# A change to a kernel

A Trainium2 kernel in raw Bass for eight cores. Each change is traced through the code before it is run; then its result is given, and at the end why.

## The inputs

From the reference program:

~~~python
kernel_name = 'mk_macaron_d1_jaxref_r8_2299a0'
~~~

The reference program's inputs, by name, type and shape, before any split over the cores:

~~~text
L0_attn_x: float32 [4, 1024, 128]
L0_attn_Wq: float32 [128, 128]
L0_attn_bq: float32 [128]
L0_attn_Wk: float32 [128, 128]
L0_attn_bk: float32 [128]
L0_attn_Wv: float32 [128, 128]
L0_attn_bv: float32 [128]
L0_attn_Wo: float32 [128, 128]
L0_attn_bo: float32 [128]
L0_ffn_Wg: float32 [128, 8]
L0_ffn_bg: float32 [8]
L0_ffn_W1: float32 [8, 128, 512]
L0_ffn_b1: float32 [8, 512]
L0_ffn_W2: float32 [8, 512, 128]
L0_ffn_b2: float32 [8, 128]
~~~

## The kernel

This version passes the check below. Parts that the changes do not touch are left out, as marked.

~~~python
from contextlib import ExitStack
import numpy as np
import concourse.bass as bass
import concourse.mybir as mybir
F32 = mybir.dt.float32
F32R = mybir.dt.float32r
U32 = mybir.dt.uint32
ALU = mybir.AluOpType
ACT = mybir.ActivationFunctionType
AX = mybir.AxisListType
P = 128
D = 128
B, S = 4, 1024
CORES = 8
CORES_PER_SEQ = CORES // B
OWN = S // CORES_PER_SEQ
TILES = S // P
EPS = 1e-5
E = 8
F = 512
HC = F // P
CH = 512
CT = CH // P
W_RING = 4
H_RING = 2
C_RING = 4
SPLIT_AHEAD = 3
GATE_AT = 1
BIASES = E * HC + E
BUSY_FFN = 5, 12
BUSY_LOGITS, BUSY_HIDDEN = 3, 2
BUSY = {("max", 0, 2): 5, ("turn_xn",): 6, ("max", 0, 4): 2, ("max", 0, 5): 4, ("place", 0): 6, ("turn_max",): 2}
BUSY |= {("max", 1, n): 1 for n in range(8)}
BUSY_DEN = 13
OWN_FIRST = 2
UNIT = 2
LAG = 2
H, DH = 16, 8
HG = 4
G = H // HG
SLOT = P // HG
ROWS = SLOT // DH
PARTS = ROWS - 1
SUM_ROW = 1
KT = S // P
QT = OWN // P
HALF = 512
PAIR = 2
RING = 7
QUERY, KEY, QUERY_SWAPPED, KEY_SWAPPED, VALUE = range(5)
MATS = 5
ATT_LOADS = 5 + G
SCALE = 1.0 / float(np.sqrt(DH))
C_ID, C_IOTA = 0, P
C_MB2 = P + CT * E
C_SLOT = C_MB2 + 1
C_END = C_SLOT + HG
def wait(eng, sem, n):
    if n > 0:
        eng.wait_ge(sem, n)
def three_pass(pe, out, lhs, rhs, start, stop, passes=range(3)):
    pairs = ((0, 0), (1, 0), (0, 1))
    for n in passes:
        a, b = pairs[n]
        ins = pe.matmul(out, lhs[a], rhs[b], start=start and n == 0, stop=stop and n == len(pairs) - 1)
    return ins
class Scope:
    def __init__(self, nc, ctx, tag):
        self.nc, self.ctx, self.tag = nc, ctx, tag
    def sb(self, name, shape, dt=F32):
        return self.ctx.enter_context(self.nc.sbuf_tensor(f"{self.tag}_{name}", shape, dt))
    def psum(self, name, shape):
        return self.ctx.enter_context(self.nc.psum_tensor(f"{self.tag}_{name}", shape, F32))
    def sem(self, name):
        return self.ctx.enter_context(self.nc.semaphore(f"{self.tag}_{name}"))
# ... lines 76 to 86 left out
        self.ones_row = k.sb("ones_row", [1, P])
# ... lines 88 to 90 left out
        self.xn_t = self.turned[:, 0:2, :]
# ... lines 92 to 95 left out
        self.xn_others = self.region[:, 3 * F:4 * F]
        self.att_w_raw = self.region[:, (W_RING // 2) * 2 * F:][:, 0:MATS * D].rearrange("p (m d) -> p m d", m=MATS)
        self.att_w = [k.sb(f"att_w_{p}", [P, MATS, D], F32R) for p in ("hi", "lo")]
        self.wo = k.sb("wo", [P, G, D])
        self.b_qk = k.sb("b_qk", [P, MATS])
        self.b_v = k.sb("b_v", [1, D])
# ... lines 102 to 130 left out
def part(h):
    return slice(h * OWN, (h + 1) * OWN)
def att_statistics(dve, kept, h):
    base = 2 * QT * h
    for t in range(QT):
        at = slice(h * OWN + t * P, h * OWN + (t + 1) * P)
        dve.bn_stats(kept.att_stats[:, t, :], kept.x_all[:, at]).then_inc(kept.ln_step, 1)
    dve.wait_ge(kept.ln_step, base + QT)
    for t in range(QT):
        dve.bn_aggr(kept.att_mean_var[:, t, :], kept.att_stats[:, t, :]).then_inc(kept.ln_step, 1)
    dve.wait_ge(kept.ln_step, base + 2 * QT)
    dve.tensor_scalar(kept.att_var_eps[:, :], kept.att_mean_var[:, :, 1], EPS, None, ALU.add).then_inc(kept.var_ready, 1)
def att_root(pool, kept, h):
    pool.wait_ge(kept.var_ready, h + 1)
    pool.tensor_tensor(kept.att_rstd[:, :], kept.att_var_eps[:, :], kept.half_power[:, :], ALU.pow).then_inc(kept.rstd_ready, 1)
def att_normalise(dve, kept, h):
    dve.wait_ge(kept.rstd_ready, h + 1)
    for t in range(QT):
        at = slice(h * OWN + t * P, h * OWN + (t + 1) * P)
        dve.tensor_scalar(kept.xn[:, t, :], kept.x_all[:, at], kept.att_mean_var[:, t, 0:1],
                          kept.att_rstd[:, t:t + 1], ALU.subtract, ALU.mult).then_inc(kept.xn_ready, 1)
def project(pe, kept, out, m, h):
    if h == 1:
        return pe.matmul(out, kept.att_w_raw[:, m, :], kept.xn_others, start=True, stop=True)
    return three_pass(pe, out, [w[:, m, :] for w in kept.att_w], [kept.xn_t[:, p, part(h)] for p in range(2)], True, True)
# ... lines 156 to 158 left out
    for table, (out, bank, w) in enumerate(((a, made, m), (b, swapped, m + 2))):
# ... lines 160 to 169 left out
def keep_busy(pe, out, left, right, n):
    for _ in range(n):
        pe.matmul(out, left, right, start=True, stop=True)
def slot_rows(kept, n):
    return kept.cst[:, C_SLOT:C_SLOT + HG].unsqueeze(2).to_broadcast([P, HG, n])
def fill_spread(pool, kept):
    pool.memset(kept.spread[:, :].bitcast(F32), 0.0).then_inc(kept.spread_filled, 1)
    pool.wait_ge(kept.spread_filled, 1)
    out = kept.spread[:, ROWS:].rearrange("p (j c) -> p j c", j=HG)[:, :, 0:SLOT:ROWS]
    pool.tensor_copy(out, kept.ident[:, 0:HG * DH].rearrange("p (j d) -> p j d", j=HG)).then_inc(kept.spread_filled, 1)
def spread(kept, j, r):
    return kept.spread[:, j * P + ROWS - r:(j + 1) * P + ROWS - r]
def place_queries(sp, kept, out, g, done):
    rows = slice(g * P // ROWS, (g + 1) * P // ROWS)
    for r, p in enumerate((kept.high, kept.high, kept.low)):
        sp.dma_start(out[r::ROWS, :].bitcast(F32), p[QUERY][rows, :].bitcast(F32)).then_inc(done, 16)
def place_keys(sp, kept, out, g, j, h, done, low_waited=None):
    rows = slice((g * HG + j) * DH, (g * HG + j + 1) * DH)
    for r, p in ((0, kept.high), (2, kept.high), (1, kept.low)):
        if p is kept.low and low_waited is not None:
            sp.wait_ge(*low_waited)
        sp.dma_start(out[j * SLOT + r:(j + 1) * SLOT:ROWS, j, :].bitcast(F32),
                     p[KEY][rows, part(h)].bitcast(F32)).then_inc(done, 16)
def ffn_phase(nc, tag, kept, n_tokens, ffn, first, c_dram, out_dram):
    NCH = n_tokens // CH
    LAST = NCH * E - 1
    x_all, ident, w_hi, w_lo, xn_t = kept.x_all, kept.ident, kept.w_hi, kept.w_lo, kept.xn_t
    iota = kept.cst[:, C_IOTA:C_IOTA + CT * E].rearrange("p (t e) -> p t e", e=E)
    with ExitStack() as ctx:
# ... lines 199 to 232 left out
        def own_pair(n):
            return h_ps[:, 2 * n:2 * n + 2, :]
# ... lines 235 to 271 left out
        LOADS = 4
        FILLED = 4 * first
# ... lines 274 to 278 left out
        def t_use(what, k):
            return t_uses.index((what, k))
        UNITS = HC // UNIT
        def unit(n):
            return slice(n * UNIT, (n + 1) * UNIT)
        def added(i):
            k, e = divmod(i, E)
            return k * (E - 1) + e
        def tokens(k):
            return slice(k * CH, (k + 1) * CH)
        def bodies(body):
            for k in range(NCH):
                body(k, first_chunk=k == 0, last=k == NCH - 1)
# ... lines 292 to 294 left out
            def store_rows(k):
                sp.wait_ge(t_drained, t_use("gate", k - 1) + 1)
                sp.dma_start(c_dram[k], c_rows[:, :]).then_inc(c_stored, 16)
                sp.wait_ge(c_stored, 16 * (k + 1))
            def widen(i):
                k, e = divmod(i, E)
                if i >= C_RING:
                    sp.wait_ge(y_scaled, i - C_RING + 1)
                sp.dma_start(c_wide[:, i % C_RING, :], c_dram[k][e, :].partition_broadcast(P)).then_inc(c_copied[i % C_RING], 16)
# ... lines 304 to 361 left out
            def root(k):
                pool.wait_ge(var_ready, k + 1)
                pool.tensor_tensor(rstd[:, :], var_eps[:, :], kept.half_power[:, :], ALU.pow).then_inc(rstd_ready, 1)
            def exponential(k):
                pool.wait_ge(shift_ready, 2 * (k + 1))
                pool.tensor_tensor(e_logit[:, :, :], kept.e_base[:, :, :], shifted[:, :, :], ALU.pow).then_inc(exp_ready, 1)
# ... lines 368 to 379 left out
            def step(ins):
                ins.then_inc(dve_step, 1)
                steps[0] += 1
            def settled():
                dve.wait_ge(dve_step, steps[0])
            def layernorm_stats(k):
                for t in range(CT):
                    step(dve.bn_stats(stats[:, t, :], x_all[:, k * CH + t * P:k * CH + (t + 1) * P]))
                settled()
                for t in range(CT):
                    step(dve.bn_aggr(mean_var[:, t, :], stats[:, t, :]))
                settled()
                dve.tensor_scalar(var_eps[:, :], mean_var[:, :, 1], EPS, None, ALU.add).then_inc(var_ready, 1)
            def layernorm_apply(k):
                dve.wait_ge(rstd_ready, k + 1)
                for t in range(CT):
                    dve.tensor_scalar(xn[:, t, :], x_all[:, k * CH + t * P:k * CH + (t + 1) * P], mean_var[:, t, 0:1],
                                      rstd[:, t:t + 1], ALU.subtract, ALU.mult).then_inc(xn_ready, 1)
            def transposed_low(k):
                dve.wait_ge(xhi_ready, k + 1)
                dve.tensor_tensor(xn_t[:, 1, tokens(k)], xn_whole[:, :], xn_t[:, 0, tokens(k)].bitcast(F32),
                                  ALU.subtract).then_inc(xlo_ready, 1)
            def wide(ap, n=E):
                return ap.unsqueeze(2).to_broadcast([P, CT, n])
            def gate_shift(k):
                dve.wait_ge(g_filled, k + 1)
                for t in range(CT):
                    step(dve.max(top[:, t, :], g_ps[:, t, :]))
                settled()
                dve.tensor_tensor(shifted[:, :, 0:E], g_ps[:, :, :], wide(top[:, :, 0]), ALU.subtract).then_inc(shift_ready, 1)
                dve.tensor_tensor(shifted[:, :, E], top[:, :, 1], top[:, :, 0], ALU.subtract).then_inc(shift_ready, 1)
            def gate_places(k):
                for t in range(CT):
                    step(dve.max_index(top_at[:, t, :], top[:, t, :], g_ps[:, t, :]))
                settled()
                dve.tensor_copy(top_atf[:, :, :], top_at[:, :, 0:2]).then_inc(logit_read, 1)
                dve.wait_ge(logit_read, k + 1)
                step(dve.tensor_tensor(hit[:, :, :, :], iota.unsqueeze(2).to_broadcast([P, CT, 2, E]),
                                       top_atf[:, :, :].unsqueeze(3).to_broadcast([P, CT, 2, E]), ALU.is_equal))
            def gate_weights(k):
                dve.wait_ge(exp_ready, k + 1)
                settled()
                step(dve.tensor_reduce(e_sum[:, :], e_logit[:, :, 0:E], AX.X, ALU.add))
                step(dve.tensor_scalar(e_two[:, :], e_logit[:, :, E], 1.0, None, ALU.add))
                step(dve.tensor_tensor(second_part[:, :, :], hit[:, :, 1, :], wide(e_logit[:, :, E]), ALU.mult))
                settled()
                step(dve.scalar_tensor_tensor(denominator[:, :], e_sum[:, :], 1e-8, e_two[:, :], ALU.mult, ALU.add))
                step(dve.tensor_tensor(numerator[:, :, :], hit[:, :, 0, :], second_part[:, :, :], ALU.add))
                settled()
                step(dve.reciprocal(reciprocal[:, :], denominator[:, :]))
                settled()
            def gate_combine(k):
                dve.tensor_tensor(comb[:, :, :], numerator[:, :, :], wide(reciprocal[:, :]), ALU.mult).then_inc(comb_ready, 1)
            def scale_result(i):
                k, e = divmod(i, E)
                dve.wait_ge(c_copied[i % C_RING], 16 * (i // C_RING + 1))
                dve.wait_ge(w2_done, i + 1)
                out = y_sum[:, k, :] if e == 0 else y_part[:, i % 2, :]
                dve.scalar_tensor_tensor(out, y_ps[:, i % 2, :], kept.b_col[:, E * HC + e:E * HC + e + 1],
                                         c_wide[:, i % C_RING, :], ALU.add, ALU.mult).then_inc(y_scaled, 1)
            def sum_result(i):
                k, e = divmod(i, E)
                if e == 0:
                    return
                dve.wait_ge(y_scaled, i + 1)
                wait(dve, y_added, added(i - 1))
                dve.tensor_tensor(y_sum[:, k, :], y_sum[:, k, :], y_part[:, i % 2, :], ALU.add).then_inc(y_added, 1)
            def hidden_low(i, n):
                dve.wait_ge(hi_ready, UNITS * i + (n + 1))
                wait(dve, w2_done, i - 1)
                c = unit(n)
                dve.tensor_tensor(h_lo[:, i % 2, c], h[:, i % H_RING, c], h_hi[:, i % 2, c].bitcast(F32),
                                  ALU.subtract).then_inc(lo_ready, 1)
            def add_result(k):
                n = t_use("y", k)
                dve.wait_ge(t_filled, n + 1)
                dve.tensor_tensor(x_all[:, tokens(k)], x_all[:, tokens(k)], t_ps[:, :], ALU.add).then_inc(t_drained, 1)
            def split(e):
                if e < SPLIT_AHEAD:
                    dve.wait_ge(w_high_act, e + 1)
                else:
                    dve.wait_ge(w_loaded[e % W_RING], 32 * (e // W_RING + 1))
                    dve.tensor_copy(w_hi[:, e, :], w_raw[:, e % W_RING, :]).then_inc(w_high, 1)
                    dve.wait_ge(w_high, e - SPLIT_AHEAD + 1)
                dve.tensor_tensor(w_lo[:, e, :], w_raw[:, e % W_RING, :], w_hi[:, e, :].bitcast(F32),
                                  ALU.subtract).then_inc(w_split, 1)
# ... lines 466 to 536 left out
            def own_maximum(n):
                dve.wait_ge(own_max_filled, n + 1)
                dve.tensor_reduce(kept.neg_max_part[:, 0, 2 * n:2 * n + 2, 0], own_pair(n), AX.X, ALU.max,
                                  negate=True).then_inc(own_max_read, 1)
# ... lines 541 to 553 left out
        def _(act):
            def transposed_high(k, n):
                act.wait_ge(t_filled, n + 1)
                wait(act, xlo_ready, k)
                wait(act, g_filled, k)
                act.activation(xn_whole[:, :], t_ps[:, :], ACT.Copy).then_inc(t_drained, 1)
                act.wait_ge(t_drained, n + 1)
                act.activation(xn_t[:, 0, tokens(k)], xn_whole[:, :], ACT.Copy).then_inc(xhi_ready, 1)
            def gate_out(k, n):
                act.wait_ge(t_filled, n + 1)
                wait(act, c_stored, 16 * k)
                act.activation(c_rows[:, :], t_ps[0:E, :], ACT.Copy, scale=0.5).then_inc(t_drained, 1)
            def gelu(k, e, n):
                i = k * E + e
                if i >= H_RING:
                    act.wait_ge(lo_ready, UNITS * (i - H_RING) + n + 1)
                for c in range(n * UNIT, (n + 1) * UNIT):
                    act.wait_ge(h_filled, first + HC * i + (c + 1))
                    act.activation(h[:, i % H_RING, c, :], h_ps[:, c, :], ACT.Gelu_apprx_tanh,
                                   bias=kept.b_col[:, e * HC + c:e * HC + c + 1]).then_inc(gelu_done, 1)
            def hidden_high(i, n):
                act.wait_ge(gelu_done, HC * i + (n + 1) * UNIT)
                wait(act, w2_done, i - 1)
                act.activation(h_hi[:, i % 2, unit(n)], h[:, i % H_RING, unit(n)], ACT.Copy).then_inc(hi_ready, 1)
            def weights_high(e):
                act.wait_ge(w_loaded[e % W_RING], 32)
                act.activation(w_hi[:, e, :], w_raw[:, e, :], ACT.Copy).then_inc(w_high_act, 1)
# ... lines 581 to 591 left out
            def body(k, first_chunk, last):
                for e in range(E):
# ... lines 594 to 596 left out
                    for n in range(UNITS):
# ... lines 598 to 600 left out
                        if first and last and (e, n) == (4, UNITS - 1):
                            act.wait_ge(t_filled, t_use("att_xn", NCH) + 1)
                            act.activation(xn_t[:, 0, part(0)], t_ps[:, :], ACT.Copy).then_inc(kept.xhi_ready, 1)
                        if i > 0:
                            hidden_high(i - 1, n)
# ... lines 606 to 613 left out
        def _(pe):
            def turn(n, ins_of):
                wait(pe, t_drained, n)
                for t in range(CT):
                    ins = ins_of(t)
                ins.then_inc(t_filled, 1)
            def turn_xn(k, n):
                def tile(t):
                    pe.wait_ge(xn_ready, CT * k + t + 1)
                    return pe.transpose(t_ps[:, t * P:(t + 1) * P], xn[:, t, :], ident)
                turn(n, tile)
            def logit_bias(k):
                wait(pe, logit_read, k)
                pe.matmul(g_ps[:, :, :], kept.ones_row[:, :], kept.bg_row[:, :].unsqueeze(1).to_broadcast([1, CT, E]),
                          start=True, stop=False)
            def logits(k, n):
                pe.wait_ge(t_drained, n + 1)
                for t in range(CT):
                    ins = pe.matmul(g_ps[:, t, :], xn_whole[:, t * P:(t + 1) * P], kept.wg[:, :], start=False, stop=t == CT - 1)
                ins.then_inc(g_filled, 1)
            def turn_gate(k, n):
                pe.wait_ge(comb_ready, k + 1)
                turn(n, lambda t: pe.transpose(t_ps[0:E, t * P:(t + 1) * P], comb[:, t, :], ident))
            def turn_result(k):
                pe.wait_ge(y_added, added(k * E + E - 1))
                turn(t_use("y", k), lambda t: pe.transpose(t_ps[:, t * P:(t + 1) * P], y_sum[:, k, t * P:(t + 1) * P], ident))
            def first_product(k, e):
                i = k * E + e
                def block(c, passes):
                    at = slice(c * P, (c + 1) * P)
                    return three_pass(pe, h_ps[:, c, :], [w_hi[:, e, at], w_lo[:, e, at]],
                                      [xn_t[:, p, tokens(k)] for p in range(2)], True, True, passes)
# ... lines 646 to 650 left out
                for c in range(HC):
                    if i > 0:
                        pe.wait_ge(gelu_done, HC * i + (c + 1 - HC))
                    block(c, range(2, 3) if c in ahead else range(3)).then_inc(h_filled, 1)
            def second_product(i):
                e = i % E
                wait(pe, y_scaled, i - 1)
                for c in range(HC):
                    if c % UNIT == 0:
                        pe.wait_ge(lo_ready, UNITS * i + c // UNIT + 1)
                    at = slice(F + c * P, F + (c + 1) * P)
                    ins = three_pass(pe, y_ps[:, i % 2, :], [w_hi[:, e, at], w_lo[:, e, at]],
                                     [h_hi[:, i % 2, c, :], h_lo[:, i % 2, c, :]], c == 0, c == HC - 1)
                ins.then_inc(w2_done, 1)
# ... lines 665 to 681 left out
            def body(k, first_chunk, last):
                for e in range(E):
# ... lines 684 to 698 left out
                    if first and last and e in (5, 6):
                        m, what = ((KEY, "att_key"), (QUERY, "att_query"))[e - 5]
                        pe.wait_ge(kept.att_w_split, 2)
                        pe.wait_ge(t_drained, t_use(what, NCH))
                        wait(pe, logit_read, NCH)
                        wait(pe, swapped_read, e - 5)
                        project(pe, kept, t_ps[:, :], m, 0).then_inc(t_filled, 1)
                        project(pe, kept, g_bank[:, :], m + 2, 0).then_inc(swapped_filled, 1)
                    if i >= LAG:
                        second_product(i - LAG)
# ... lines 709 to 713 left out
            def own_maximum(n):
                if n == 0:
                    pe.wait_ge(kept.query_placed[0], 16 * PARTS)
                    pe.wait_ge(gelu_done, HC * NCH * E)
                    pe.wait_ge(kept.own_placed[0], 16 * PARTS)
                for q in (2 * n, 2 * n + 1):
                    ins = pe.matmul(h_ps[:, q, :], kept.first_query[:, q * P:(q + 1) * P], kept.own_keys[:, 0, :],
                                    start=True, stop=True)
                ins.then_inc(own_max_filled, 1)
# ... lines 723 to 729 left out
def attention_phase(nc, tag, kept):
    x_all, ident = kept.x_all, kept.ident
    with ExitStack() as ctx:
        ph = Scope(nc, ctx, tag)
        BLOCKS = OWN // SLOT
        DEN_STEPS = 4
        SLOTS = (RING + 1) // 2
# ... lines 737 to 758 left out
        values_filled = ph.sem("values_filled")
        pro_filled = ph.sem("pro_filled")
# ... lines 761 to 775 left out
        out_done = ph.sem("out_done")
        UNITS = HG * QT * 2
        PAIRS = HG // PAIR
        POS = PAIRS * KT
        EXPS = PAIR * POS
        def unit(u):
            j, rest = divmod(u, 2 * QT)
            return j, rest // 2, rest % 2
        PAIRS_OF_MAX = HG * QT // 2
        start = [("max", 0, 2), ("max", 0, 3), ("turn_xn",), ("max", 0, 4), ("project",), ("max", 0, 5)]
        start += [("max", 0, 6), ("place", 0), ("place", 1), ("max", 0, 7), ("values",)]
        start += [("max", 1, n) for n in range(PAIRS_OF_MAX)] + [("turn_max",)]
        readers = {"project": 2, "place": 2, "values": 2}
        start_slot = {}
        for u in start:
            after_values = len(start_slot) > start.index(("values",))
            n = len(start_slot)
            start_slot[u] = (0, 1, 3)[(n - start.index(("values",)) - 1) % 3] if after_values else n % SLOTS
        def start_banks(u):
            return all_ps[:, 2 * start_slot[u]:2 * start_slot[u] + 2, :]
        def start_drained(u):
            return pro_drained[start_slot[u]]
        def start_count(u):
            return sum(readers.get(v[0], 1) for v in start[:start.index(u) + 1] if start_slot[v] == start_slot[u])
        def start_place(u):
            return [v for v in start if v != ("values",)].index(u) + 1
        def placed(t):
            return 16 * PARTS * (0, 1, 3, 5)[t]
        S_RING = RING // 2
        A_RING = RING - S_RING
        SUMS_AT = 1
        DEN_AT = range(2, 2 + DEN_STEPS)
        OUTPUT_AT, LAST_OUTPUT_AT = 9, POS - 1
        TURN_AT = POS - 2
        TURN, OUTPUT = UNITS, UNITS + 1
        a_uses = [[[] for p in range(POS)] for g in range(G)]
        coming = [(t, u) for t in range(1, G) for u in range(UNITS)]
        for g in range(G - 1):
            for p in range(POS):
                at_once = 3 - p % 2 if g == 0 and p < 12 else 2
                if g == G - 2 and not coming:
                    at_once = 0
                a_uses[g][p] = [coming.pop(0) for n in range(at_once)]
            a_uses[g][TURN_AT].append((g + 1, TURN))
            if g > 0:
                a_uses[g][OUTPUT_AT].append((g, OUTPUT))
        assert not coming
        EARLY = 2
        a_order = [use for g in range(G) for p in range(POS) for use in a_uses[g][p]]
        def place(t, u):
            return a_order.index((t, u))
        def a_bank(n):
            return ring_ps[:, n % A_RING, :]
        def s_bank(n):
            return ring_ps[:, A_RING + n % S_RING, :]
        WIDE = RING // PAIR
        def wide_bank(p):
            return ring_ps[:, p % WIDE * PAIR:(p % WIDE + 1) * PAIR, :]
        def out_tile(s, q):
            if s == G - 1:
                return ring_ps[:, q, 0:D]
            bank = a_bank(place(s + 1, OUTPUT)) if s < G - 2 else ring_ps[:, RING - 1, :]
            return bank[:, q * D:(q + 1) * D]
        def wait_output(eng, s):
            if s < G - 2:
                eng.wait_ge(a_filled, place(s + 1, OUTPUT) + 1)
            else:
                eng.wait_ge(out_done, s - (G - 2) + 1)
        block = ctx.enter_context(nc.Block())
        @block.sync
        def _(sp):
# ... lines 847 to 856 left out
            for g in range(G):
                t = g + 2
                for j in range(HG):
                    if t < G:
                        if t < len(keys):
                            sp.wait_ge(key_filled[t], 2 * HG)
                        else:
                            sp.wait_ge(s_filled, EXPS * (t - len(keys) + 1))
                        sp.wait_ge(key_placed[j], placed(t - 1))
                        for h in range(2):
# ... lines 867 to 871 left out
        def _(pool):
# ... lines 873 to 875 left out
            for h in range(2):
                at = slice(h * QT, (h + 1) * QT)
                pool.memset(value[:, at, :, :], 0.0).then_inc(value_filled, 1)
                pool.wait_ge(value_filled, 2 * h + 1)
                pool.memset(value[:, at, :, SUM_ROW:SUM_ROW + 1], 1.0).then_inc(value_filled, 1)
            pool.memset(max_cols[:, :, :], 0.0).then_inc(filled, 1)
            def fill(out):
                pool.memset(out.bitcast(F32), 0.0).then_inc(key_zeroed, 1)
            pool.wait_ge(kept.low_ready[KEY], 2)
            fill(keys[2][1])
            for u in (("project",), ("values",)):
                pool.wait_ge(start_drained(u), start_count(u))
            fill(keys[2][0])
            pool.wait_ge(key_zeroed, 2)
            for j in range(HG):
                for n in range(2):
                    pool.memset(keys[2][n][j * SLOT:(j + 1) * SLOT, j, :].bitcast(F32), 1.0).then_inc(key_filled[2], 1)
            pool.wait_ge(key_filled[2], 2 * HG)
            x = x_all[:, part(0)].rearrange("p (t d) -> p t d", d=D)
            pool.tensor_tensor(x, x, kept.b_o[:, :].unsqueeze(1).to_broadcast([P, QT, D]), ALU.add).then_inc(bo_added, 1)
            for s in range(G - 1):
                pool.wait_ge(den_step, DEN_STEPS * (s + 1))
                pool.tensor_tensor(head_sum[:, s % 2, :], head_sum[:, s % 2, :], den_back[:, :], ALU.mult).then_inc(head_scaled, 1)
        @block.vector
        def _(dve):
            def start_maximum(h, n):
                u = ("max", h, n)
                j, q = divmod(2 * n, QT)
                dve.wait_ge(pro_filled, start_place(u))
                dve.tensor_reduce(neg_max_part[:, h, q:q + 2, j], start_banks(u), AX.X, ALU.max,
                                  negate=True).then_inc(start_drained(u), 1)
            def maximum(t, u):
                n = place(t, u)
                if u == 0:
                    dve.wait_ge(max_ready, t)
                dve.wait_ge(a_filled, n + 1)
                j, q, h = unit(u)
                dve.tensor_reduce(neg_max_part[:, h, q, j:j + 1], a_bank(n), AX.X, ALU.max,
                                  negate=True).then_inc(a_drained, 1)
            cols = max_cols[:, :, :].rearrange("p q (j c) -> p q j c", c=SLOT)
            def max_columns(t):
                for out in (neg_max[:, :, :], cols[:, :, :, ROWS - 1].bitcast(F32R)):
                    dve.tensor_tensor(out, neg_max_part[:, 0], neg_max_part[:, 1], ALU.min).then_inc(max_joined, 1)
                dve.wait_ge(max_joined, 2 * (t + 1))
                dve.tensor_tensor(cols[:, :, :, 2 * ROWS - 1], neg_max[:, :, :], cols[:, :, :, ROWS - 1],
                                  ALU.subtract).then_inc(max_ready, 1)
            def queries_with_max(t, bank, drained):
                dve.tensor_tensor(query_max[:, t % 2, :], query[t % 2][:, :].bitcast(F32), bank, ALU.add).then_inc(drained, 1)
            def den(s, n):
# ... lines 925 to 932 left out
                elif n == 1:
                    ins = dve.reciprocal(den_r[:, :], block_sum[:, :, SUM_ROW])
                elif n == 2:
                    ins = dve.tensor_copy(blocks, den_r[:, :].unsqueeze(2).to_broadcast([P, BLOCKS, SLOT]))
                elif n == 3:
                    wait(dve, head_scaled, s)
                    ins = dve.transpose(den_back[:, :], blocks.rearrange("p b c -> p (b c)"))
                ins.then_inc(den_step, 1)
            att_statistics(dve, kept, 1)
            start_maximum(0, 2)
            att_normalise(dve, kept, 1)
            start_maximum(0, 3)
            start_maximum(0, 4)
            u = ("project",)
            rotate(dve, kept, KEY, 1, start_banks(u)[:, 0, :], start_banks(u)[:, 1, :],
                   [(pro_filled, start_place(u))] * 2, [(start_drained(u), start_count(u) - 1), (start_drained(u), start_count(u))])
            for n in range(5, PAIRS_OF_MAX):
                start_maximum(0, n)
            for n in range(PAIRS_OF_MAX):
                start_maximum(1, n)
            for n in range(PAIRS_OF_MAX - 3, PAIRS_OF_MAX):
                dve.wait_ge(start_drained(("max", 1, n)), start_count(("max", 1, n)))
            dve.wait_ge(filled, 1)
            max_columns(0)
            for n in range(EARLY):
                maximum(*a_uses[0][0][n])
            u = ("turn_max",)
            dve.wait_ge(pro_filled, start_place(u))
            queries_with_max(0, start_banks(u)[:, 0, :], start_drained(u))
            def add_output(bank, done):
                dve.wait_ge(bo_added, 1)
                dve.tensor_tensor(x_all[:, part(0)], x_all[:, part(0)], bank, ALU.add).then_inc(done, 1)
            for g in range(G):
                for p in range(POS):
                    for t, u in a_uses[g][p][EARLY if (g, p) == (0, 0) else 0:]:
                        n = place(t, u)
                        if u < UNITS:
                            maximum(t, u)
                        elif u == TURN:
                            dve.wait_ge(a_filled, n + 1)
                            queries_with_max(t, a_bank(n), a_drained)
                        else:
                            dve.wait_ge(a_filled, n + 1)
                            add_output(a_bank(n), a_drained)
                        if u == UNITS - 1:
                            dve.wait_ge(a_drained, place(t, u) + 1)
                            max_columns(t)
                    if p in DEN_AT and g > 0:
# ... lines 981 to 989 left out
            for at in tiles:
                dve.tensor_tensor(head_sum[:, s % 2, at], o_ps[:, at], den_back[:, at], ALU.mult).then_inc(head_scaled, 1)
            dve.wait_ge(out_added, 1)
            for q, at in enumerate(tiles):
                dve.wait_ge(out_done, q + 2)
                dve.tensor_tensor(x_all[:, at], x_all[:, at], out_tile(s, q), ALU.add).then_inc(out_added, 1)
        @block.scalar
        def _(act):
            act.activation(den_r[0:1, 0:1], kept.ones_row[0:1, 0:1], ACT.Exp).then_inc(exp_loaded, 1)
            u = ("turn_xn",)
            act.wait_ge(pro_filled, start_place(u))
            act.activation(kept.xn_others, start_banks(u)[:, 0, :], ACT.Copy).then_inc(start_drained(u), 1)
            for h in range(2):
                act.activation(keys[1][h], slot_rows(kept, OWN), ACT.Copy).then_inc(key_filled[1], 1)
            def take_keys(j):
                u = ("place", j // 2)
                act.wait_ge(pro_filled, start_place(u))
                act.wait_ge(kept.max_rows_filled, 1)
                act.activation(keys[0][1][:, j, :], start_banks(u)[:, j % 2, :], ACT.Identity,
                               bias=kept.max_rows[:, j:j + 1]).then_inc(start_drained(u), 1)
            def take_values(h):
                u = ("values",)
                act.wait_ge(values_filled, h + 1)
                act.wait_ge(value_filled, 2 * (h + 1))
                act.activation(value[:, h * QT:(h + 1) * QT, :, 0::ROWS],
                               start_banks(u)[:, h, :].rearrange("p (t h d) -> p t h d", t=QT, h=H), ACT.Copy).then_inc(start_drained(u), 1)
            for j in range(HG):
                take_keys(j)
            for h in range(2):
                take_values(h)
            def take_sums(s):
                act.wait_ge(o_done, KT * (s + 1))
                if s >= 2:
                    wait_output(act, s - 2)
                act.activation(head_sum[:, s % 2, :], o_ps[:, :], ACT.Copy).then_inc(sum_ready, 1)
            for g in range(G):
                for p in range(POS):
                    k, pair = divmod(p, PAIRS)
                    wait(act, o_done, g * KT + (k - 1))
                    if g < G - 1:
                        for n in range(PAIR):
                            act.wait_ge(s_filled, g * EXPS + (PAIR * p + n + 1))
                            act.activation(prob[:, k % 2, pair * PAIR + n, :], s_bank(g * EXPS + PAIR * p + n), ACT.Exp,
                                           scale=SCALE).then_inc(exp_done, 1)
                    else:
                        heads = slice(pair * PAIR, (pair + 1) * PAIR)
                        act.wait_ge(s_filled, g * EXPS + (PAIR * p + PAIR))
                        act.activation(prob[:, k % 2, heads, :], wide_bank(p), ACT.Exp,
                                       scale=SCALE).then_inc(exp_done, PAIR)
                    if p == SUMS_AT and g > 0:
                        take_sums(g - 1)
        @block.tensor
        def _(pe):
            def busy(out, n):
                keep_busy(pe, out, kept.w_hi[:, 0, 0:P], kept.w_hi[:, 0, 0:OWN], n)
            def make(u):
                first, second = start_banks(u)[:, 0, :], start_banks(u)[:, 1, :]
                wait(pe, start_drained(u), start_count(u) - readers.get(u[0], 1))
                busy(first, BUSY.get(u, 0))
                if u[0] == "turn_xn":
                    pe.wait_ge(kept.xn_ready, 2 * QT)
                    for t in range(QT):
                        ins = pe.transpose(first[:, t * P:(t + 1) * P], kept.xn[:, t, :], ident)
                elif u[0] == "project":
                    pe.wait_ge(start_drained(("turn_xn",)), start_count(("turn_xn",)))
                    project(pe, kept, first, KEY, 1)
                    ins = project(pe, kept, second, KEY_SWAPPED, 1)
                elif u[0] == "place":
                    heads = (2 * u[1], 2 * u[1] + 1)
                    pe.wait_ge(kept.spread_filled, 2)
                    pe.wait_ge(kept.high_ready[KEY], 2)
                    for j in heads:
                        for r in (0, 2):
                            pe.matmul((first, second)[j % 2], spread(kept, j, r), kept.high[KEY][:, part(1)], start=r == 0, stop=False)
                    pe.wait_ge(kept.low_ready[KEY], 2)
                    for j in heads:
                        ins = pe.matmul((first, second)[j % 2], spread(kept, j, 1), kept.low[KEY][:, part(1)], start=False, stop=True)
                elif u[0] == "max":
                    j, q = divmod(2 * u[2], QT)
                    if q == 0:
                        if u[1] == 0:
                            pe.wait_ge(own_placed[j], 16 * PARTS)
                        else:
                            placing = ("place", j // 2)
                            pe.wait_ge(start_drained(placing), start_count(placing) - 1 + j % 2)
                    for n, out in enumerate((first, second)):
                        ins = pe.matmul(out, query[0][:, (q + n) * P:(q + n + 1) * P], keys[0][u[1]][:, j, :], start=True, stop=True)
                elif u[0] == "turn_max":
                    pe.wait_ge(max_ready, 1)
                    for q in range(QT):
                        ins = pe.transpose(first[:, q * P:(q + 1) * P], max_cols[:, q, :], ident)
                ins.then_inc(pro_filled, 1)
            def value_tile(n):
                h, t = divmod(n, QT)
                u = ("values",)
                wait(pe, start_drained(u), start_count(u) - readers["values"])
                out = start_banks(("values",))[:, h, t * D:(t + 1) * D]
                at = slice(n * P, (n + 1) * P)
                if h == 1:
                    pe.matmul(out, kept.xn_others[:, t * P:(t + 1) * P], kept.att_w_raw[:, VALUE, :], start=True, stop=False)
                else:
                    three_pass(pe, out, [kept.xn_t[:, p, at] for p in range(2)], [w[:, VALUE, :] for w in kept.att_w], True, False)
                ins = pe.matmul(out, kept.ones_row[:, :], kept.b_v[:, :], start=False, stop=True)
                if t == QT - 1:
                    ins.then_inc(values_filled, 1)
            def maximum(t, u):
                n = place(t, u)
                j, q, h = unit(u)
                wait(pe, a_drained, n - A_RING + 1)
                if u == 0:
                    pe.wait_ge(query_placed[t % 2], 16 * PARTS * (t // 2 + 1))
                if (q, h) == (0, 0):
                    pe.wait_ge(key_placed[j], placed(t))
                pe.matmul(a_bank(n), query[t % 2][:, q * P:(q + 1) * P], keys[t % len(keys)][h][:, j, :],
                          start=True, stop=True).then_inc(a_filled, 1)
            def turn_max(t):
                n = place(t, TURN)
                wait(pe, a_drained, n - A_RING + 1)
                pe.wait_ge(max_ready, t + 1)
                for q in range(QT):
                    ins = pe.transpose(a_bank(n)[:, q * P:(q + 1) * P], max_cols[:, q, :], ident)
                ins.then_inc(a_filled, 1)
            def take(g, p, n):
                for t, u in a_uses[g][p][n:n + 1]:
                    if u < UNITS:
                        maximum(t, u)
                    elif u == TURN:
                        turn_max(t)
                    else:
                        output(t - 1)
            def score(g, p, n):
                k, pair = divmod(p, PAIRS)
                i = PAIR * p + n
                if i == 0:
                    if g == 0:
                        pe.wait_ge(start_drained(("values",)), start_count(("values",)))
                        pe.wait_ge(start_drained(("turn_max",)), start_count(("turn_max",)))
                    else:
                        pe.wait_ge(a_drained, place(g, TURN) + 1)
                if g < G - 1:
                    wait(pe, exp_done, g * EXPS + i - S_RING + 1)
                    out = s_bank(g * EXPS + i)
                else:
                    if n == 0:
                        pe.wait_ge(exp_done, g * EXPS + PAIR * max(p - WIDE + 1, 0))
                    out = wide_bank(p)[:, n, :]
                pe.matmul(out, keys[g % len(keys)][k // QT][:, pair * PAIR + n, k % QT * P:(k % QT + 1) * P], query_max[:, g % 2, :],
                          start=True, stop=True).then_inc(s_filled, 1)
            def sums(g, k):
                pe.wait_ge(exp_done, g * EXPS + HG * (k + 1))
                if k == 0:
                    wait(pe, sum_ready, g)
                for j in range(HG):
                    ins = pe.matmul(o_ps[j * SLOT:(j + 1) * SLOT, :], value[:, k, g * HG + j, :], prob[:, k % 2, j, :],
                                    start=k == 0, stop=k == KT - 1)
                ins.then_inc(o_done, 1)
            def output(s):
                if s < G - 2:
                    pe.wait_ge(a_drained, place(s + 1, OUTPUT) - A_RING + 1)
                for q in range(QT):
                    pe.wait_ge(head_scaled, s + 1 + (q if s == G - 1 else 0))
                    ins = pe.matmul(out_tile(s, q), head_sum[:, s % 2, q * P:(q + 1) * P], kept.wo[:, s, :],
                                    start=True, stop=True)
                    if s == G - 1 or q == QT - 1:
                        ins.then_inc(out_done if s >= G - 2 else a_filled, 1)
            for u in start[:-1]:
                if u != ("values",):
                    make(u)
                if u[0:2] == ("max", 1):
                    value_tile(u[2])
            for n in range(EARLY):
                u = ("max", 1, PAIRS_OF_MAX - 2)
                pe.wait_ge(start_drained(u), start_count(u))
                take(0, 0, n)
            make(start[-1])
            for g in range(G):
                for p in range(POS):
                    k, pair = divmod(p, PAIRS)
                    for n in range(PAIR):
                        score(g, p, n)
                        if (g, p) != (0, 0) or n >= EARLY:
                            take(g, p, n)
                    for n in range(PAIR, len(a_uses[g][p])):
                        take(g, p, n)
                    if p == 0 and g > 0:
                        sums(g - 1, KT - 1)
                    if k >= 1 and pair == PAIRS - 1:
                        sums(g, k - 1)
                    if (g, p) == (G - 1, LAST_OUTPUT_AT):
                        output(g - 1)
            sums(G - 1, KT - 1)
            busy(ring_ps[:, RING - 2, :], BUSY_DEN)
            output(G - 1)
def program(nc, a, out):
    with ExitStack() as ctx:
        kept = Kept(nc, ctx)
        c_dram = [nc.dram_tensor(f"combine_weights{n}", (E, CH), F32, kind="Internal").ap() for n in range(3)]
        ffn_phase(nc, "ffn1", kept, S, a, True, c_dram[0:2], None)
        attention_phase(nc, "attn", kept)
        ffn_phase(nc, "ffn2", kept, OWN, a, False, c_dram[2:], out)
def constants():
    c = np.zeros((P, C_END), np.float32)
    c[:, C_ID:C_ID + P] = np.eye(P)
    c[:, C_IOTA:C_IOTA + CT * E] = np.tile(np.arange(E), CT)
    c[:, C_MB2] = np.arange(P) // E == 1
    c[:, C_SLOT:C_SLOT + HG] = np.arange(P)[:, None] // SLOT == np.arange(HG)
    return c
def token_order(core):
    return np.roll(np.arange(S), -OWN * (core % CORES_PER_SEQ))
def rotary_table(order):
    freq = 1.0 / 10000.0 ** (np.arange(0, DH, 2) / DH)
    freqs = np.concatenate((freq, freq))[::2]
    angle = order[None, :] * np.repeat(freqs, 2)[:, None]
    sign = np.where(np.arange(DH) % 2, 1, -1)[:, None]
    table = np.stack((np.cos(angle), sign * np.sin(angle)), axis=1)
    return np.tile(table, (H, 1, 1)).reshape(P, 2 * S).astype(np.float32)
def shared_arrays(inputs):
    a = {n: np.ascontiguousarray(inputs["L0_ffn_" + n]) for n in ("Wg", "bg", "W1", "b1", "W2", "b2")}
    swapped = np.arange(D) ^ 1
    q, k, v = (inputs["L0_attn_W" + n] for n in "qkv")
    a["W"] = np.stack((q, k, q[:, swapped], k[:, swapped], v))
    q, k, v = (inputs["L0_attn_b" + n] for n in "qkv")
    a["b_qk"] = np.stack((q, k, q[swapped], k[swapped], v), axis=1)
    a["b_v"] = np.ascontiguousarray(inputs["L0_attn_bv"])
    a["b_o"] = np.ascontiguousarray(inputs["L0_attn_bo"])
    a["Wo"] = np.ascontiguousarray(inputs["L0_attn_Wo"])
    a["constants"] = constants()
    return a
def core_arrays(x, core):
    order = token_order(core)
    return {"x": np.ascontiguousarray(x[core // CORES_PER_SEQ][order]), "rope": rotary_table(order)}
def kernel(**inputs):
# ... lines 1222 to 1227 left out
    args = {n: nc.dram_tensor(f"in_{n}", v.shape, mybir.dt.from_np(v.dtype), kind="ExternalInput").ap()
            for n, v in arrays[0].items()}
    out = nc.dram_tensor("out_0", (OWN, D), F32, kind="ExternalOutput").ap()
# ... lines 1231 to 1234 left out
~~~

## The check

Each version is built for the chip and then run in the instruction-level simulator with its race detector on. The run must end, and the outputs must be finite and agree with the reference within bounds. A version can fail by a data race, a semaphore race, a deadlock, NaN or inf, wrong values, a read of memory that it has not written, or a refusal by the build. The simulator fills memory that was never written with NaN and refuses most reads of bytes that still belong to an earlier tile.

## Change 1, to the kernel above

~~~diff
--- before.py
+++ after.py
@@ -29,10 +29,10 @@
 BIASES = E * HC + E
 BUSY_FFN = 5, 12
 BUSY_LOGITS, BUSY_HIDDEN = 3, 2
-BUSY = {("max", 0, 2): 5, ("turn_xn",): 6, ("max", 0, 4): 2, ("max", 0, 5): 4, ("place", 0): 6, ("turn_max",): 2}
-BUSY |= {("max", 1, n): 1 for n in range(8)}
+BUSY = {("turn_xn",): 6, ("max", 0, 3): 2, ("max", 0, 4): 3, ("max", 0, 5): 3, ("place", 0): 4}
+BUSY |= {("max", 1, n): 1 if n < 5 else 2 for n in range(8)}
 BUSY_DEN = 13
-OWN_FIRST = 2
+OWN_FIRST = 1
 UNIT = 2
 LAG = 2
 H, DH = 16, 8
@@ -782,23 +782,22 @@
             j, rest = divmod(u, 2 * QT)
             return j, rest // 2, rest % 2
         PAIRS_OF_MAX = HG * QT // 2
-        start = [("max", 0, 2), ("max", 0, 3), ("turn_xn",), ("max", 0, 4), ("project",), ("max", 0, 5)]
-        start += [("max", 0, 6), ("place", 0), ("place", 1), ("max", 0, 7), ("values",)]
+        start = [("max", 0, 1), ("turn_xn",), ("max", 0, 2), ("max", 0, 3), ("project",), ("max", 0, 4), ("max", 0, 5)]
+        start += [("place", 0), ("max", 0, 6), ("place", 1), ("max", 0, 7)]
         start += [("max", 1, n) for n in range(PAIRS_OF_MAX)] + [("turn_max",)]
         readers = {"project": 2, "place": 2, "values": 2}
-        start_slot = {}
-        for u in start:
-            after_values = len(start_slot) > start.index(("values",))
-            n = len(start_slot)
-            start_slot[u] = (0, 1, 3)[(n - start.index(("values",)) - 1) % 3] if after_values else n % SLOTS
+        start_slot = {u: (0, 1, 3)[n % 3] for n, u in enumerate(start)}
+        start_slot[("values",)] = 2
         def start_banks(u):
             return all_ps[:, 2 * start_slot[u]:2 * start_slot[u] + 2, :]
         def start_drained(u):
             return pro_drained[start_slot[u]]
         def start_count(u):
+            if u == ("values",):
+                return readers["values"]
             return sum(readers.get(v[0], 1) for v in start[:start.index(u) + 1] if start_slot[v] == start_slot[u])
         def start_place(u):
-            return [v for v in start if v != ("values",)].index(u) + 1
+            return start.index(u) + 1
         def placed(t):
             return 16 * PARTS * (0, 1, 3, 5)[t]
         S_RING = RING // 2
@@ -820,8 +819,10 @@
             if g > 0:
                 a_uses[g][OUTPUT_AT].append((g, OUTPUT))
         assert not coming
-        EARLY = 2
+        EARLY, EARLY_READ = 4, 2
         a_order = [use for g in range(G) for p in range(POS) for use in a_uses[g][p]]
+        early = a_order[:EARLY]
+        later_uses = [[[use for use in uses if use not in early] for uses in group] for group in a_uses]
         def place(t, u):
             return a_order.index((t, u))
         def a_bank(n):
@@ -883,8 +884,7 @@
                 pool.memset(out.bitcast(F32), 0.0).then_inc(key_zeroed, 1)
             pool.wait_ge(kept.low_ready[KEY], 2)
             fill(keys[2][1])
-            for u in (("project",), ("values",)):
-                pool.wait_ge(start_drained(u), start_count(u))
+            pool.wait_ge(values_filled, 1)
             fill(keys[2][0])
             pool.wait_ge(key_zeroed, 2)
             for j in range(HG):
@@ -939,8 +939,9 @@
                     ins = dve.transpose(den_back[:, :], blocks.rearrange("p b c -> p (b c)"))
                 ins.then_inc(den_step, 1)
             att_statistics(dve, kept, 1)
+            start_maximum(0, 1)
+            att_normalise(dve, kept, 1)
             start_maximum(0, 2)
-            att_normalise(dve, kept, 1)
             start_maximum(0, 3)
             start_maximum(0, 4)
             u = ("project",)
@@ -954,17 +955,19 @@
                 dve.wait_ge(start_drained(("max", 1, n)), start_count(("max", 1, n)))
             dve.wait_ge(filled, 1)
             max_columns(0)
-            for n in range(EARLY):
-                maximum(*a_uses[0][0][n])
-            u = ("turn_max",)
-            dve.wait_ge(pro_filled, start_place(u))
-            queries_with_max(0, start_banks(u)[:, 0, :], start_drained(u))
+            for t, u in early[:EARLY_READ]:
+                maximum(t, u)
+            turn = ("turn_max",)
+            dve.wait_ge(pro_filled, start_place(turn))
+            queries_with_max(0, start_banks(turn)[:, 0, :], start_drained(turn))
+            for t, u in early[EARLY_READ:]:
+                maximum(t, u)
             def add_output(bank, done):
                 dve.wait_ge(bo_added, 1)
                 dve.tensor_tensor(x_all[:, part(0)], x_all[:, part(0)], bank, ALU.add).then_inc(done, 1)
             for g in range(G):
                 for p in range(POS):
-                    for t, u in a_uses[g][p][EARLY if (g, p) == (0, 0) else 0:]:
+                    for t, u in later_uses[g][p]:
                         n = place(t, u)
                         if u < UNITS:
                             maximum(t, u)
@@ -1013,10 +1016,10 @@
                 act.wait_ge(value_filled, 2 * (h + 1))
                 act.activation(value[:, h * QT:(h + 1) * QT, :, 0::ROWS],
                                start_banks(u)[:, h, :].rearrange("p (t h d) -> p t h d", t=QT, h=H), ACT.Copy).then_inc(start_drained(u), 1)
+            take_values(0)
             for j in range(HG):
                 take_keys(j)
-            for h in range(2):
-                take_values(h)
+            take_values(1)
             def take_sums(s):
                 act.wait_ge(o_done, KT * (s + 1))
                 if s >= 2:
@@ -1079,17 +1082,18 @@
                     for q in range(QT):
                         ins = pe.transpose(first[:, q * P:(q + 1) * P], max_cols[:, q, :], ident)
                 ins.then_inc(pro_filled, 1)
+            def value_bias(h):
+                pe.matmul(start_banks(("values",))[:, h, :], kept.ones_row[:, :], kept.b_v[:, :].unsqueeze(1).to_broadcast([1, QT, D]),
+                          start=True, stop=False)
             def value_tile(n):
                 h, t = divmod(n, QT)
                 u = ("values",)
-                wait(pe, start_drained(u), start_count(u) - readers["values"])
                 out = start_banks(("values",))[:, h, t * D:(t + 1) * D]
                 at = slice(n * P, (n + 1) * P)
                 if h == 1:
-                    pe.matmul(out, kept.xn_others[:, t * P:(t + 1) * P], kept.att_w_raw[:, VALUE, :], start=True, stop=False)
+                    ins = pe.matmul(out, kept.xn_others[:, t * P:(t + 1) * P], kept.att_w_raw[:, VALUE, :], start=False, stop=t == QT - 1)
                 else:
-                    three_pass(pe, out, [kept.xn_t[:, p, at] for p in range(2)], [w[:, VALUE, :] for w in kept.att_w], True, False)
-                ins = pe.matmul(out, kept.ones_row[:, :], kept.b_v[:, :], start=False, stop=True)
+                    ins = three_pass(pe, out, [kept.xn_t[:, p, at] for p in range(2)], [w[:, VALUE, :] for w in kept.att_w], False, t == QT - 1)
                 if t == QT - 1:
                     ins.then_inc(values_filled, 1)
             def maximum(t, u):
@@ -1109,14 +1113,14 @@
                 for q in range(QT):
                     ins = pe.transpose(a_bank(n)[:, q * P:(q + 1) * P], max_cols[:, q, :], ident)
                 ins.then_inc(a_filled, 1)
-            def take(g, p, n):
-                for t, u in a_uses[g][p][n:n + 1]:
-                    if u < UNITS:
-                        maximum(t, u)
-                    elif u == TURN:
-                        turn_max(t)
-                    else:
-                        output(t - 1)
+            def take(use):
+                t, u = use
+                if u < UNITS:
+                    maximum(t, u)
+                elif u == TURN:
+                    turn_max(t)
+                else:
+                    output(t - 1)
             def score(g, p, n):
                 k, pair = divmod(p, PAIRS)
                 i = PAIR * p + n
@@ -1153,24 +1157,28 @@
                     if s == G - 1 or q == QT - 1:
                         ins.then_inc(out_done if s >= G - 2 else a_filled, 1)
             for u in start[:-1]:
-                if u != ("values",):
-                    make(u)
-                if u[0:2] == ("max", 1):
-                    value_tile(u[2])
-            for n in range(EARLY):
-                u = ("max", 1, PAIRS_OF_MAX - 2)
+                make(u)
+                if u == ("max", 0, 1):
+                    for h in range(2):
+                        value_bias(h)
+                    for n in range(QT):
+                        value_tile(n)
+                if u[0:2] == ("max", 1) and u[2] < QT:
+                    value_tile(QT + u[2])
+            for n, use in enumerate(early):
+                u = ("max", 1, PAIRS_OF_MAX - 2 + n // 2)
                 pe.wait_ge(start_drained(u), start_count(u))
-                take(0, 0, n)
+                take(use)
             make(start[-1])
             for g in range(G):
                 for p in range(POS):
                     k, pair = divmod(p, PAIRS)
                     for n in range(PAIR):
                         score(g, p, n)
-                        if (g, p) != (0, 0) or n >= EARLY:
-                            take(g, p, n)
-                    for n in range(PAIR, len(a_uses[g][p])):
-                        take(g, p, n)
+                        for use in later_uses[g][p][n:n + 1]:
+                            take(use)
+                    for use in later_uses[g][p][PAIR:]:
+                        take(use)
                     if p == 0 and g > 0:
                         sums(g - 1, KT - 1)
                     if k >= 1 and pair == PAIRS - 1:
~~~

### Trace

1. The hunks, in order.
 - Constants: BUSY, OWN_FIRST 2 to 1.
 - `start`: ("max",0,1) enters and ("values",) leaves; `start_slot` becomes `(0, 1, 3)[n % 3]`, values are pinned to slot 2; `start_count`, `start_place`.
 - EARLY 2 to 4, EARLY_READ, `early`, `later_uses`.
 - Pool: the wait before `fill(keys[2][0])` becomes `values_filled` >= 1.
 - Vector prologue order; then the order of early maxima around turn_max; then the main loop uses `later_uses`.
 - ACT: `take_values(0)` moves in front of the key copies.
 - PE: `value_bias`, `value_tile` without its own bias matmul; `take(use)`; the prologue loop and the early loop with waits on ("max",1,6 + n // 2).

2. The new order, by index: 0 max01, 1 turn_xn, 2 max02, 3 max03, 4 project, 5 max04, 6 max05, 7 place0, 8 max06, 9 place1, 10 max07, 11 to 18 max10 to max17, 19 turn_max. With `(0, 1, 3)[n % 3]`:
 - slot 0 (banks 0, 1): max01, max03, max05, place1, max11, max14, max17;
 - slot 1 (banks 2, 3): turn_xn, project, place0, max07, max12, max15, turn_max;
 - slot 3 (banks 6, 7): max02, max04, max06, max10, max13, max16;
 - slot 2 (banks 4, 5): values.
 In the old version the units after values began again at slot 0: max16 in slot 0, max17 in slot 1, turn_max in slot 3.

3. Does OWN_FIRST = 1 leave a column of `neg_max_part` unwritten? `own_maximum(0)` writes q 0:2 of head 0; `start_maximum(0, 1)` gives divmod(2, 4) = (0, 2), so q 2:4 of head 0. The loops that call `own_maximum` are left out, but the constant and the new unit match.

4. Can the prologue stall? PE order max01, turn_xn: turn_xn waits `xn_ready` 2 * QT, and the Vector engine normalises after max01 only. max03 (slot 0) waits for max01 drained. project (slot 1) waits for turn_xn drained by ACT. max04 (slot 3) waits for max02. place0 waits slot 1 at 3 (turn_xn 1, project 2). max07 waits slot 1 at 5, which ACT gives after `take_values(0)` and two key copies. `take_values(0)` needs `values_filled` 1, sent after max01 by PE, and `value_filled` 2, sent by Pool before its later waits. Vector order 01, 02, 03, 04, project, 05 to 07, then 10 to 17 follows PE order. Every wait has a source ahead of it.

5. Is sharing one `pro_drained` between ACT and Vector a semaphore race? In slot 1, project's two increments cannot come before PE has waited on turn_xn's, and max07's cannot come before PE has waited for 5. Only one engine increments at a time, each round gated by PE. This closes at `wait(pe, start_drained(u), start_count(u) - readers.get(u[0], 1))`.

6. `value_bias(h)`: one matmul with K = 1, output one whole bank of [P, 512], rhs [1, 4, 128] by a zero step. It has the same form as `logit_bias`. The tiles then run with start=False. The Trainium skill's PSUM page says that a first_mm matmul clears and then sets the bits over the columns it writes, here all 512, so each tile adds to the bias. Both halves lie in separate banks (4 and 5), so neither start clears the other. Banks 4, 5 have no other prologue user, so dropping the drain wait costs nothing. `value_tile(4..7)` read `xn_others`; project on the same queue already waited for turn_xn drained.

7. Pool's `fill(keys[2][0])` now waits only for the own half of the values. What `keys[2][0]` overlays is in left-out lines. `values_filled` 1 follows the three-pass own tiles, the last printed prologue readers of `xn_t` and `att_w`; the raw weights and `xn_others` are still to be read. The printed lines do not decide it.

8. The early takes. `a_order[:4]` is place 0 to 3, so `a_bank(0..3)` is `ring_ps[:, 0..3]`, A_RING = 4. Where does `ring_ps` lie? Its definition is left out, but the banks are constrained: `all_ps` spans 8 banks, which is all of PSUM, so `ring_ps` (7 banks) must overlay it. The old code wrote `a_bank(0)` and `a_bank(1)` after waiting for max16, then slot 0, with max17 in slot 1 undrained and turn_max next into bank 6. A contiguous ring beginning at bank 1 would have put `a_bank(1)` on bank 2, under max17's read. So the ring begins at bank 0, and `a_bank(0..3)` are banks 0 to 3.

9. New waits for them: n = 0 and 1 wait `("max", 1, 6)`, slot 3, count 6 of `pro_drained[3]`; n = 2 and 3 wait max17, slot 0. Banks 0 and 1 belong to slot 0, whose last unit is max17. What else stands between `take(early[0])` and the Vector read of max17? In `maximum(t, u)`: `wait(pe, a_drained, n - A_RING + 1)` is for n = 0 a count of -3, no wait. `query_placed[1]` and `key_placed[0]` are DMA counts for group 1, which in the printed code do not follow max17's reduction. So once the Vector engine has drained max16, PE may write bank 0, while the Vector engine is only beginning `start_maximum(1, 7)`, a `tensor_reduce` over banks 0 and 1. The take for n = 1 does the same to bank 1. No edge orders the two.

10. Does queue order help? PE's queue orders its own writes: max17's fill, then the early take. The reader is another engine, and its release is `start_drained(("max", 1, 7))`, waited on only at n = 2. The PSUM page of the Trainium skill states that a TensorE write against a VectorE read on one bank and quadrant at the same time is a collision. Even without an overlap in time, the data of max17 can be replaced before it is read.

11. Second place: early takes 2 and 3 write banks 2 and 3 (max15 was drained before max17, by Vector order). Then `make(start[-1])` puts turn_max in slot 1, `first` = bank 2. Its waits are slot 1 at the count before turn_max, already met, and `max_ready` 1. So the transposes overwrite `a_bank(2)`, while the Vector engine reads turn_max before `early[EARLY_READ:]`. The maximum of place 2 is then taken over the transposed columns: wrong data on every schedule, though PE's writes are in order and the turn read comes after its fill.

12. The main loop: `later_uses` removes exactly the four early uses, two or three of them from position 0 and the rest from position 1, on both engines in the same order. `score` waits for values at 2 and turn_max drained. These agree.

13. Weighing: the early waits would fit max16 in slot 0, max17 in slot 1 and turn_max in slot 3, but the new modulo begins with 11 units in front of max10 and turns the rotation by two. The unordered PE write to banks 0 and 1 against the Vector read of max17 is met first and is present in the dependency graph whatever the timing; the overwrite of bank 2 follows. The forecast is a data race in PSUM, with the unseen definition of `ring_ps` as the remaining doubt.

Verdict before the run: it fails with a data race (chance of passing: 6 in 100).

### Result

The version failed with a data race.

~~~text
PsumBankConflict: PSUM bank conflict (core 0): PE WRITE(attn_all_ps) and the earlier DVE READ(attn_all_ps) both use PSUM bank 0, partitions 0-31, and nothing orders them: the earlier instruction is DVE instruction #205 and engine PE is only synchronized with DVE instructions through #204.
Prior Instruction I-1596 : DVE TensorReduce wait:S[attn_pro_filled]>=19 out=[dt.float32@kept_neg_max_part_set+27:[[32, 128], [4, 2]]] in=[dt.float32@attn_all_ps_set:[[4096, 128], [512, 2], [1, 512]]] op=AluOpType.max axis=AxisListType.X negate=True  update:S[attn_pro_drained0]++1
Current Instruction I-2333 :  PE Matmult wait:S[attn_key_placed0]>=48 out=[dt.float32@attn_all_ps_set:[[4096, 128], [1, 512]]] in=[dt.float32r@attn_key_set+2048:[[8192, 128], [1, 512]], dt.float32r@attn_query_set:[[512, 128], [1, 128]]] start_tensor_calc=True stop_tensor_calc=True tile_size=(128, 128) tile_position=(0, 0)  update:S[attn_a_filled]++1
~~~

## Trying a fix

Steps 8 to 11 found it: PE I-2333 is early take 0, writing bank 0; DVE I-1596, instruction #205, is max17's read, and PE's wait for max16 reaches only #204. Starting the rotation one slot later gives max16, max17 and turn_max slots 0, 1 and 3, matching the early waits.

~~~diff
--- before.py
+++ after.py
@@ -787,5 +787,5 @@
         start += [("max", 1, n) for n in range(PAIRS_OF_MAX)] + [("turn_max",)]
         readers = {"project": 2, "place": 2, "values": 2}
-        start_slot = {u: (0, 1, 3)[n % 3] for n, u in enumerate(start)}
+        start_slot = {u: (0, 1, 3)[(n + 1) % 3] for n, u in enumerate(start)}
         start_slot[("values",)] = 2
         def start_banks(u):
~~~

The slots are only renamed, so every prologue count stays the same. Takes 0 and 1 follow max16's read of banks 0 and 1, takes 2 and 3 follow max17's read of banks 2 and 3, and turn_max uses bank 6, which score waits for. Remaining risks are turn_xn's busy writes reaching bank 6 early, and a later fault that this one hid, such as Pool's shortened wait before filling keys[2][0]. Passing is likely. Chance of passing: 86 in 100.

The patched version passed the check.

The pass confirms the renamed slots. The patch cures the fault: each pair of early takes now follows the last prologue reader of its banks, with turn_max elsewhere, and no wait is added. It gives up no part of the change, and no other place to mend shows in the printed code. The forecast's worry over early busy writes in bank 6 rested on left-out lines; the patched version was not run on a chip.

## Why change 1 failed

The rule comes from the message: a write and an earlier read by another engine in one PSUM bank and quadrant need an order between them. Before the change, restarting the rotation after values put max16, max17 and turn_max in slots 0, 1 and 3, so the two early takes of that version, into banks 0 and 1, followed the read of max16 there. A chip could be harmed: the Trainium skill's PSUM page says that overlapping TensorE writes and VectorE reads there raise an error and mostly return wrong data (not run).

The trace in hindsight. The forecast was right; steps 8 and 9 decided it. Step 8 inferred the start of `ring_ps`, whose definition is left out, from the printed order of the old code, and the message confirms bank 0.

Step 4: "follows PE order" is false. PE makes ("project",) before ("max", 0, 4), while Vector reads them the other way round; no wait closes a cycle there.

Step 10: "waited on only at n = 2" is false; n = 3 waits on it too.

Step 11's second fault holds in the code, though no run showed it alone; the patched version lacks it, because ("turn_max",) then lies in slot 3, bank 6. Steps 3 and 7 rested on left-out lines, and step 7 left its question open. The pass of the patched version agrees with step 3 and with the shorter wait of step 7, but no run tested either alone.

To carry over. When a change reorders a list whose index selects PSUM banks, recompute which unit is last in each bank, and check that every later writer is ordered after that unit's read, by a wait on that read or on something that itself comes after it.
